# A change to a kernel

A Trainium2 kernel in raw Bass. Each change is traced through the code before it is run; then its result is given, and at the end why.

## The kernel

This version passes the check below. Lines that stand in the diff are not repeated here, as marked.

~~~python
from contextlib import ExitStack
import numpy as np
import concourse.bass as bass
from concourse import mybir
ALU = mybir.AluOpType
ACT = mybir.ActivationFunctionType
AX_X = mybir.AxisListType.X
F32 = mybir.dt.float32
F32R = mybir.dt.float32r
U32 = mybir.dt.uint32
P = 128
F = 32
D = 64
O = 128
H = O // 2
TB = 8
N = TB * D
Q = 4
FQ = F // Q
# ... lines 20 to 36 stand in the diff
        for part in range(2):
            for m in range(FQ):
                row_f[q * 32 + part * FQ + m] = q * FQ + m
    sel0 = np.zeros((P, C0, P), np.float32)
    for k in range(C0):
        for g in range(4):
            for i in range(F):
                shift = 16 if k == 4 else 4 * k + g
                sel0[row_f == (i + shift) % F, k, g * F + i] = 1.0
    sel1 = np.zeros((P, C1 // Q, P), np.float32)
    for c in range(C1 // Q):
        for j in range(2):
            sel1[(row_f >= 0) & (row_f % FQ == 2 * c + j), c, j * H:(j + 1) * H] = 1.0
    both = np.concatenate([sel0, sel1, np.eye(P, dtype=np.float32)[:, None, :]], axis=1)
    return np.ascontiguousarray(both.reshape(P, -1))
def dlrm_tower(nc, dense, ids, tables, Wt1, bt1, Wt2, bt2, Wt3, W0, b0, W1, b1, consts, out):
    B, ND = dense.shape
    TILES = B // TB
    BG = B // P
# ... lines 56 to 79 stand in the diff
        def pb(name, shape):
            return ctx.enter_context(nc.psum_tensor(name, shape, F32))
# ... lines 82 to 90 stand in the diff
        w0s = sb("w0s", [P, 20, F])
        w_hi = sb("w_hi", [P, C0 + C1, P], F32R)
        w_lo = sb("w_lo", [P, C0 + C1, P], F32R)
        b0_sb = sb("b0_sb", [P, 1])
        b1_sb = sb("b1_sb", [P, 1])
# ... lines 96 to 108 stand in the diff
        zA = sb("zA", [P, B])
        zB = sb("zB", [P, B])
        wtA = sb("wtA", [P, M1])
        wtB = sb("wtB", [P, M1])
        wt2 = sb("wt2", [P, K1, M2])
# ... lines 114 to 137 stand in the diff
        dense_t_done = sem("dense_t_done")
        hid_done = sem("hid_done")
        zeroed = sem("zeroed")
        parts_zeroed = sem("parts_zeroed")
        sel_done = sem("sel_done")
        w0s_done = sem("w0s_done")
        w1s_done = sem("w1s_done")
        transposed = sem("transposed")
        w_hi_done = sem("w_hi_done")
        w_lo_done = sem("w_lo_done")
        rem_w_done = sem("rem_w_done")
        dense_done = sem("dense_done")
        x_in = [sem(f"x_in{k}") for k in range(NBUF)]
        spread_done = sem("spread_done")
        mult_done = sem("mult_done")
        hi_done = sem("hi_done")
        pool_lo_done = sem("pool_lo_done")
        dve_lo_done = sem("dve_lo_done")
        prod_done = sem("prod_done")
        out0_read = sem("out0_read")
        out1_read = sem("out1_read")
        sum0_done = sem("sum0_done")
        sum1_done = sem("sum1_done")
        m1_done = sem("m1_done")
        h1_done = sem("h1_done")
        m2_done = sem("m2_done")
        h2_done = sem("h2_done")
        m3_done = sem("m3_done")
# ... lines 166 to 181 stand in the diff
        block = ctx.enter_context(nc.Block())
        @block.sync
        def _(sp):
            sp.dma_start(idx[:, :, :], ids.rearrange("(g p) f -> p g f", p=P)).then_inc(idx_in, 16)
            sp.dma_start(const[:, :, :], consts.rearrange("p (n m) -> p n m", m=P)).then_inc(c_in, 16)
            sp.dma_start(w0, W0).then_inc(w_in, 16)
            sp.dma_start(w1, W1.rearrange("o (h m) -> o h m", m=F)).then_inc(w_in, 16)
            sp.dma_start(b0_sb[:, :], b0.rearrange("(o a) -> o a", a=1)).then_inc(m_in, 16)
            sp.dma_start(b1_sb[:, :], b1.rearrange("(o a) -> o a", a=1)).then_inc(m_in, 16)
            sp.dma_start(dense_sb[:, :, :], dense.rearrange("(g p) n -> p g n", p=P)).then_inc(m_in, 16)
            sp.wait_ge(zeroed, 2)
            sp.dma_start(wtA[0:ND, :], Wt1[3 * H:3 * H + ND, :]).then_inc(m_in, 16)
            sp.dma_start(wtA[H:P, :], Wt1[0:H, :]).then_inc(m_in, 16)
            sp.dma_start(wtB[:, :], Wt1[H:3 * H, :]).then_inc(m_in, 16)
            sp.dma_start(wt2[:, :, :], Wt2.rearrange("(k p) n -> p k n", p=P)).then_inc(m_in, 16)
# ... lines 197 to 234 stand in the diff
            sp.wait_ge(y_out, 16)
        @block.gpsimd
        def _(pool):
# ... lines 238 to 275 stand in the diff
                if model:
# ... lines 277 to 297 stand in the diff
                act.wait_ge(m1_done, k + 1)
                nc.scalar.activation(h1[:, k, :], mlp1(k), ACT.Relu, bias=bt1_sb[:, k:k + 1]).then_inc(h1_done, 1)
            for k in range(K2):
                act.wait_ge(m2_done, k + 1)
                nc.scalar.activation(h2[:, k, :], mlp2(k), ACT.Relu, bias=bt2_sb[:, k:k + 1]).then_inc(h2_done, 1)
            act.wait_ge(m3_done, 1)
            nc.scalar.activation(y[:, :], mlp3, ACT.Copy).then_inc(y_done, 1)
        @block.vector
        def _(dve):
            nc.vector.memset(parts[:, :, :].bitcast(F32), 0.0).then_inc(parts_zeroed, 1)
            dve.wait_ge(w_in, 32)
            step = F + 1
            def run(at, n):
                return w0[:, at:at + step * (n - 1) + 1:step]
            nc.vector.tensor_copy(w0s[:, 0, :], run(0, F))
            for s in range(1, F // 2):
                nc.vector.tensor_tensor(w0s[:, s, 0:F - s], run(s, F - s), run(F * s, F - s), ALU.add)
                nc.vector.tensor_tensor(w0s[:, s, F - s:F], run(F * (F - s), s), run(F - s, s), ALU.add)
            for r in range(4):
# ... lines 317 to 379 stand in the diff
        def _(pe):
# ... lines 381 to 394 stand in the diff
            last.then_inc(dense_t_done, 1)
            pe.wait_ge(sel_done, 1)
# ... lines 397 to 424 stand in the diff
                    if not (layer == 0 and c == C0 - 1):
# ... lines 426 to 441 stand in the diff
            for k in range(K1):
                nc.tensor.matmul(mlp1(k), wtA[:, k * P:(k + 1) * P], zA[:, :], start=True, stop=False)
                nc.tensor.matmul(mlp1(k), wtB[:, k * P:(k + 1) * P], zB[:, :], start=False, stop=True).then_inc(m1_done, 1)
            for j in range(K2):
                for k in range(K1):
                    pe.wait_ge(h1_done, k + 1)
                    last = nc.tensor.matmul(mlp2(j), wt2[:, k, j * P:(j + 1) * P], h1[:, k, :], start=(k == 0), stop=(k == K1 - 1))
                last.then_inc(m2_done, 1)
            for k in range(K2):
                pe.wait_ge(h2_done, k + 1)
                last = nc.tensor.matmul(mlp3, wt3[:, k:k + 1], h2[:, k, :], start=(k == 0), stop=(k == K2 - 1))
            last.then_inc(m3_done, 1)
_INS = (["dense_ctx", "ids"] + [f"tbl_{f}" for f in range(F)]
        + ["W_top1", "b_top1", "W_top2", "b_top2", "W_top3", "L0_rec_W0", "L0_rec_b0", "L0_rec_W1", "L0_rec_b1"])
def kernel(**inputs):
    import numpy as _np
    import concourse.bacc as _bacc
    from concourse import mybir as _mybir
    from concourse.bass_utils import run_bass_kernel_spmd as _run
    nc = _bacc.Bacc("TRN2", target_bir_lowering=False, num_devices=1)
    arrays, aps = {}, []
    for name in _INS:
        a = _np.ascontiguousarray(inputs[name])
        arrays[f"in_{name}"] = a
        aps.append(nc.dram_tensor(f"in_{name}", a.shape, _mybir.dt.from_np(a.dtype), kind="ExternalInput").ap())
    c = constants()
    arrays["in_constants"] = c
    c_ap = nc.dram_tensor("in_constants", c.shape, _mybir.dt.from_np(c.dtype), kind="ExternalInput").ap()
    out = nc.dram_tensor("out", (inputs["ids"].shape[0], 1), _mybir.dt.float32, kind="ExternalOutput").ap()
    dlrm_tower(nc, aps[0], aps[1], aps[2:2 + F], *aps[2 + F:], c_ap, out)
    r = _run(nc, [arrays], core_ids=[0])
    return r.results[0]["out"]
~~~

## The check

Each version is built for the chip and then run in the instruction-level simulator with its race detector on. The run must end, and the outputs must be finite and agree with the reference within bounds. A version can fail by a data race, a semaphore race, a deadlock, NaN or inf, wrong values, a read of memory that it has not written, or a refusal by the build. The simulator fills memory that was never written with NaN and refuses most reads of bytes that still belong to an earlier tile.

## Change 1, to the kernel above

~~~diff
--- before.py
+++ after.py
@@ -20,17 +20,24 @@
 C0 = 5
 C1 = H * F // P
 NBUF = 4
-ZBUF = 4
-LAG = 3
-GMAX = 3
+PAIR = 2
+RING = 6
+ZRING = 4
+LAG = 4
+AHEAD = 2
 ORDER1 = [(n % Q) * (C1 // Q) + n // Q for n in range(C1)]
-SLOTS = [(0, [0, 1, 2]), (0, [3, 4])]
-for a, b in ((0, 3), (3, 6), (6, 9), (9, 12), (12, 14), (14, 16)):
-    SLOTS.append((1, ORDER1[a:b]))
+PAIRS1 = [ORDER1[a:a + PAIR] for a in range(0, C1, PAIR)]
+SLOTS = [
+    (0, [0, 1], "pool"), (0, [2, 3], "vector"), (1, PAIRS1[0], "pool"), (0, [4], "vector"),
+    (1, PAIRS1[1], "pool"), (1, PAIRS1[2], "pool"), (1, PAIRS1[3], "vector"), (1, PAIRS1[4], "pool"),
+    (1, PAIRS1[5], "pool"), (1, PAIRS1[6], "vector"), (1, PAIRS1[7], "pool"),
+]
 S = len(SLOTS)
-POOL_SHARE = [2, 1, 2, 2, 2, 2, 1, 1]
+FIRST0, LAST0, FIRST1, LAST1 = 0, 3, 2, S - 1
+BANKS = [0, 1, 2, 0, 2, 1, 0, 1, 2, 1, 2]
+POOL_SLOTS = [s for s in range(S) if SLOTS[s][2] == "pool"]
 def slots_of(i, tiles):
-    return [s for s in range(S) if (s >= 2 or i < tiles) and (s < 2 or i > 0)]
+    return [s for s in range(S) if (i > 0 if SLOTS[s][0] else i < tiles)]
 def constants():
     row_f = np.full(P, -1)
     for q in range(Q):
@@ -56,24 +63,32 @@
     M1, M2 = Wt1.shape[1], Wt2.shape[1]
     K1, K2 = M1 // P, M2 // P
     NC = C0 + C1 // Q + 1
+    PIECES = BG * Q
     x_dram = nc.dram_tensor("x_dram", (F, B, D), F32).ap()
     parts_dram = nc.dram_tensor("parts_dram", (Q, 2, FQ, B, D), F32).ap()
-    def group(i, s):
-        if isinstance(i, int) and i == 0:
-            return s
-        if isinstance(i, int) and i == TILES:
-            return S * i - S + s
-        return S * i + (s + 2 - S)
-    def residue(model, s, n):
-        edge = model in (0, TILES)
-        return (s if edge else s + 2) % n
     everything = [(i, s) for i in range(TILES + 1) for s in slots_of(i, TILES)]
+    def number(i, model, s, which=("pool", "vector")):
+        chosen = [g for g in everything if SLOTS[g[1]][2] in which]
+        per = sum(x[2] in which for x in SLOTS)
+        at = chosen.index((model, s))
+        return at if isinstance(i, int) else i * per + (at - model * per)
     def before(i, model, s, lag):
         at = everything.index((model, s)) - lag
-        if at < 0:
-            return None
+        return at_group(i, model, at) if at >= 0 else None
+    def at_group(i, model, at):
         mi, ms = everything[at]
         return i + (mi - model) if mi != model else i, mi, ms
+    def last_user(i, model, s, buffer):
+        for at in range(everything.index((model, s)) - 1, -1, -1):
+            if buffer(everything[at][1]) == buffer(s):
+                return at_group(i, model, at)
+        return None
+    def bank(s):
+        return BANKS[s]
+    def part_buffer(s):
+        return s % RING
+    def z_buffer(s):
+        return POOL_SLOTS.index(s) % ZRING if s in POOL_SLOTS else None
     with ExitStack() as ctx:
         def sb(name, shape, dt=F32):
             return ctx.enter_context(nc.sbuf_tensor(name, shape, dt))
@@ -82,9 +97,11 @@
         def sem(name):
             return ctx.enter_context(nc.semaphore(name))
         idx = sb("idx", [P, BG, F], mybir.dt.int32)
-        emb = sb("emb", [P, BG, F, D])
-        emb_hi = sb("emb_hi", [P, F, D], F32R)
-        emb_lo = sb("emb_lo", [P, F, D], F32R)
+        idx_now = sb("idx_now", [P, FQ], mybir.dt.int32)
+        EMB = Q + AHEAD
+        emb = sb("emb", [P, EMB, FQ, D])
+        emb_hi = sb("emb_hi", [P, EMB, FQ, D], F32R)
+        emb_lo = sb("emb_lo", [P, EMB, FQ, D], F32R)
         const = sb("const", [P, NC, P])
         sel = sb("sel", [P, NC - 1, P], F32R)
         ident = const[:, NC - 1, :]
@@ -96,13 +113,13 @@
         x4 = sb("x4", [P, NBUF, N])
         parts = sb("parts", [P, NBUF, N], F32R)
         hid = sb("hid", [P, NBUF, N])
-        z = sb("z", [P, ZBUF, GMAX, N])
+        z = sb("z", [P, ZRING, PAIR, N])
+        z_hi = sb("z_hi", [P, RING, PAIR, N], F32R)
+        z_lo = sb("z_lo", [P, RING, PAIR, N], F32R)
         z_flat = z[:, :, :, :].rearrange("p b k n -> p (b k n)")
         w0 = z_flat[:, 0:F * F]
         w1 = z_flat[:, F * F:F * F + H * F].rearrange("p (h m) -> p h m", m=F)
-        w1s = z_flat[:, F * F + H * F:F * F + 2 * H * F].rearrange("p (m h) -> p m h", h=H)
-        z_hi = sb("z_hi", [P, ZBUF, GMAX, N], F32R)
-        z_lo = sb("z_lo", [P, ZBUF, GMAX, N], F32R)
+        w1s = hid[:, :, :].rearrange("p b n -> p (b n)").rearrange("p (m h) -> p m h", h=H)
         direct0 = sb("direct0", [P, N])
         direct1 = sb("direct1", [P, N])
         dense_sb = sb("dense_sb", [P, BG, ND])
@@ -114,24 +131,29 @@
         wt3 = sb("wt3", [P, K2])
         bt1_sb = sb("bt1_sb", [P, K1])
         bt2_sb = sb("bt2_sb", [P, K2])
-        h1 = emb[:, 0, :, :].rearrange("p f d -> p (f d)").rearrange("p (k b) -> p k b", k=K1)
-        h2 = emb[:, 1, 0:K2 * B // D, :].rearrange("p f d -> p (f d)").rearrange("p (k b) -> p k b", k=K2)
+        emb_flat = emb[:, :, :, :].rearrange("p e f d -> p (e f d)")
+        h1 = emb_flat[:, 0:K1 * B].rearrange("p (k b) -> p k b", k=K1)
+        h2 = emb_flat[:, K1 * B:(K1 + K2) * B].rearrange("p (k b) -> p k b", k=K2)
         y = sb("y", [1, B])
-        spread = [pb("spread0", [P, GMAX, N]), pb("spread1", [P, GMAX, N])]
+        spread = [pb(f"spread{k}", [P, PAIR, N]) for k in range(3)]
         out0 = pb("out0", [P, N])
         out1 = pb("out1", [P, N])
-        mlp3 = spread[1][0:1, 1, :]
+        mlp3 = spread[2][0:1, 0, :]
+        WGROUP = 3
+        WGROUPS = (C0 + C1) // WGROUP
+        def w_bank(g):
+            return spread[g % 3][:, 0, 0:WGROUP * P].rearrange("p (c n) -> p c n", n=P)
         def mlp1(k):
-            return spread[k // GMAX][:, k % GMAX, :]
+            return spread[k // PAIR][:, k % PAIR, :]
         def mlp2(k):
             return (out0, out1)[k][:, :]
         idx_in = sem("idx_in")
-        gathered = [sem(f"gathered{g}") for g in range(BG)]
+        gathered = [sem(f"gathered{p}") for p in range(EMB)]
         cut_hi = sem("cut_hi")
         cut_lo = sem("cut_lo")
-        stored_x = sem("stored_x")
-        stored_hi = sem("stored_hi")
-        stored_lo = sem("stored_lo")
+        stored = sem("stored")
+        idx_copied = sem("idx_copied")
+        loop_gathered = sem("loop_gathered")
         w_in = sem("w_in")
         c_in = sem("c_in")
         m_in = sem("m_in")
@@ -166,16 +188,22 @@
         y_done = sem("y_done")
         y_out = sem("y_out")
         LOADS = 16 * (Q + Q)
+        STORES = 16 * 3
         FIRST, LAST = 2, TILES - 2
-        assert (LAST - FIRST) % NBUF == 0
+        TURNS = (LAST - FIRST) // NBUF
+        BUSY = PIECES - EMB
+        assert (LAST - FIRST) % NBUF == 0 and BUSY % Q == Q - AHEAD and AHEAD == 2
         def iterations(eng, body):
             for i in range(FIRST):
-                body(i, i)
-            with eng.Fori(0, (LAST - FIRST) // NBUF) as turn:
+                body(i, i, None)
+            with eng.Fori(0, BUSY) as turn:
                 for r in range(NBUF):
-                    body(turn * NBUF + (FIRST + r), FIRST + NBUF + r)
+                    body(turn * NBUF + (FIRST + r), FIRST + NBUF + r, turn if r == NBUF - 1 else None)
+            with eng.Fori(BUSY, TURNS) as turn:
+                for r in range(NBUF):
+                    body(turn * NBUF + (FIRST + r), FIRST + NBUF + r, None)
             for i in range(LAST, TILES + 1):
-                body(i, i)
+                body(i, i, None)
         def landed(i, model):
             first = model % NBUF
             return (i - (first - NBUF)) * (LOADS // NBUF)
@@ -197,38 +225,49 @@
             sp.dma_start(wt3[:, :], Wt3.rearrange("(k p) n -> p (k n)", p=P), allow_slow_non_contiguous=True).then_inc(m_in, 16)
             sp.dma_start(bt1_sb[:, :], bt1.rearrange("(k p) -> p k", p=P), allow_slow_non_contiguous=True).then_inc(m_in, 16)
             sp.dma_start(bt2_sb[:, :], bt2.rearrange("(k p) -> p k", p=P), allow_slow_non_contiguous=True).then_inc(m_in, 16)
-            for g in range(BG):
-                rows = slice(g * P, (g + 1) * P)
-                sp.wait_ge(gathered[g], 16 * F)
-                sp.dma_start(x_dram[:, rows, :].rearrange("f b d -> b f d"), emb[:, g, :, :]).then_inc(stored_x, 16)
-                for part, (src, cut, stored) in enumerate(((emb_hi, cut_hi, stored_hi), (emb_lo, cut_lo, stored_lo))):
-                    sp.wait_ge(cut, g + 1)
-                    for q in range(Q):
-                        sp.dma_start(parts_dram[q, part, :, rows, :].rearrange("m b d -> b m d"),
-                                     src[:, q * FQ:(q + 1) * FQ, :].bitcast(F32)).then_inc(stored, 16)
-            sp.wait_ge(parts_zeroed, 1)
-            sp.wait_ge(stored_x, 16 * BG)
-            sp.wait_ge(stored_hi, 16 * Q * BG)
-            sp.wait_ge(stored_lo, 16 * Q * BG)
+            def store_piece(e, g, q):
+                rows, fields = bass.ds(g * P, P), bass.ds(q * FQ, FQ)
+                sp.dma_start(x_dram[fields, rows, :].rearrange("f b d -> b f d"), emb[:, e, :, :]).then_inc(stored, 16)
+                for part, src in enumerate((emb_hi, emb_lo)):
+                    dst = parts_dram.rearrange("q r m b d -> (q r m) b d")[bass.ds(q * (2 * FQ) + part * FQ, FQ), rows, :]
+                    sp.dma_start(dst.rearrange("m b d -> b m d"), src[:, e, :, :].bitcast(F32)).then_inc(stored, 16)
+            def store_ahead(e):
+                sp.wait_ge(cut_lo, e + 1)
+                store_piece(e, e // Q, e % Q)
             x_cols = x_dram.rearrange("f b d -> f (b d)")
             p_cols = parts_dram.rearrange("q r m b d -> q (r m) (b d)")
             def load(i, model):
                 buf = model % NBUF
                 cols = bass.ds(i * N, N)
                 for q in range(Q):
+                    sp.dma_start(parts[q * 32:q * 32 + 2 * FQ, buf, :].bitcast(F32), p_cols[q, :, cols]).then_inc(x_in[buf], 16)
+                for q in range(Q):
                     sp.dma_start(x4[q * 32:q * 32 + F, buf, :], x_cols[:, cols]).then_inc(x_in[buf], 16)
-                    sp.dma_start(parts[q * 32:q * 32 + 2 * FQ, buf, :].bitcast(F32), p_cols[q, :, cols]).then_inc(x_in[buf], 16)
+            for e in range(Q):
+                store_ahead(e)
+            sp.wait_ge(parts_zeroed, 1)
+            sp.wait_ge(stored, STORES * Q)
             for i in range(NBUF):
                 load(i, i)
+            for e in range(Q, EMB):
+                store_ahead(e)
+            sp.wait_ge(stored, STORES * EMB)
             def body(i, model):
-                if 0 < model <= TILES - NBUF:
-                    sp.wait_ge(spread_done, group(i, S - 1) + 1)
-                    load(i + (NBUF - 1), model + NBUF - 1)
+                sp.wait_ge(spread_done, number(i, model, LAST1) + 1)
+                load(i + (NBUF - 1), model + NBUF - 1)
             body(1, 1)
-            with sp.Fori(0, (LAST - FIRST) // NBUF - 1) as turn:
+            with sp.Fori(0, BUSY) as turn:
+                piece = turn + EMB
+                g, q = sp.snap(piece // Q), sp.snap(piece % Q)
                 for r in range(NBUF):
                     body(turn * NBUF + (FIRST + r), FIRST + NBUF + r)
-            for i in range(LAST - NBUF, TILES):
+                sp.wait_ge(cut_lo, piece + 1)
+                store_piece(0, g, q)
+                sp.wait_ge(stored, STORES * (piece + 1))
+            with sp.Fori(BUSY, TURNS - 1) as turn:
+                for r in range(NBUF):
+                    body(turn * NBUF + (FIRST + r), FIRST + NBUF + r)
+            for i in range(LAST - NBUF, TILES - NBUF + 1):
                 body(i, i)
             sp.wait_ge(y_done, 1)
             sp.dma_start(out.rearrange("(a b) n -> a (b n)", a=1), y[:, :]).then_inc(y_out, 16)
@@ -238,38 +277,66 @@
             nc.gpsimd.memset(wtA[:, :], 0.0).then_inc(zeroed, 1)
             nc.gpsimd.memset(zA[:, :], 0.0).then_inc(zeroed, 1)
             pool.wait_ge(idx_in, 16)
-            for g in range(BG):
-                for f in range(F):
+            for e in range(EMB):
+                for f in range(FQ):
+                    field = e % Q * FQ + f
                     pool.indirect_dma_start(
-                        emb[:, g, f, :], None, tables[f],
-                        bass.IndirectOffsetOnAxis(ap=idx[:, g, f:f + 1].bitcast(U32), axis=0),
-                    ).then_inc(gathered[g], 16)
-            def body(i, model):
+                        emb[:, e, f, :], None, tables[field],
+                        bass.IndirectOffsetOnAxis(ap=idx[:, e // Q, field:field + 1].bitcast(U32), axis=0),
+                    ).then_inc(gathered[e], 16)
+            def body(i, model, between=()):
+                between = list(between)
                 for s in slots_of(model, TILES):
-                    n, buf = group(i, s), residue(model, s, ZBUF)
-                    k = POOL_SHARE[s]
-                    pool.wait_ge(hi_done, n + 1)
-                    nc.gpsimd.tensor_tensor(z_lo[:, buf, 0:k, :], z[:, buf, 0:k, :],
-                                            z_hi[:, buf, 0:k, :].bitcast(F32), ALU.subtract).then_inc(pool_lo_done, 1)
-            iterations(pool, body)
+                    if s in POOL_SLOTS:
+                        pool.wait_ge(hi_done, number(i, model, s) + 1)
+                        buf = part_buffer(s)
+                        nc.gpsimd.tensor_tensor(z_lo[:, buf, :, :], z[:, z_buffer(s), :, :],
+                                                z_hi[:, buf, :, :].bitcast(F32), ALU.subtract).then_inc(pool_lo_done, 1)
+                        if between:
+                            between.pop(0)()
+            def busy_turn(turn, k, g):
+                q = (k + AHEAD) % Q
+                def fetch_indices():
+                    pool.wait_ge(stored, STORES * (turn + EMB))
+                    nc.gpsimd.tensor_copy(idx_now[:, :], idx[:, g, q * FQ:(q + 1) * FQ]).then_inc(idx_copied, 1)
+                    pool.wait_ge(idx_copied, turn + 1)
+                def gather(f):
+                    pool.indirect_dma_start(
+                        emb[:, 0, f, :], None, tables[q * FQ + f],
+                        bass.IndirectOffsetOnAxis(ap=idx_now[:, f:f + 1].bitcast(U32), axis=0),
+                    ).then_inc(loop_gathered, 16)
+                steps = [fetch_indices] + [lambda f=f: gather(f) for f in range(FQ)]
+                for r in range(NBUF):
+                    body(turn * NBUF + (FIRST + r), FIRST + NBUF + r, steps[3 * r:3 * r + 3])
+            for i in range(FIRST):
+                body(i, i)
+            with pool.Fori(0, BUSY // Q) as v:
+                for k in range(Q):
+                    busy_turn(v * Q + k, k, bass.ds(v + (1 + (k >= Q - AHEAD)), 1))
+            for k in range(BUSY % Q):
+                busy_turn(BUSY // Q * Q + k, k, BG - 1)
+            with pool.Fori(BUSY, TURNS) as turn:
+                for r in range(NBUF):
+                    body(turn * NBUF + (FIRST + r), FIRST + NBUF + r)
+            for i in range(LAST, TILES + 1):
+                body(i, i)
         @block.scalar
         def _(act):
             act.wait_ge(w_in, 32)
             nc.scalar.activation(w1s.rearrange("p m h -> p h m"), w1, ACT.Copy).then_inc(w1s_done, 1)
             act.wait_ge(c_in, 16)
             nc.scalar.activation(sel[:, :, :], const[:, 0:NC - 1, :], ACT.Copy).then_inc(sel_done, 1)
-            for c in range(0, C0 + C1, GMAX):
-                act.wait_ge(transposed, c // GMAX + 1)
-                nc.scalar.activation(w_hi[:, c:c + GMAX, :], spread[c // GMAX % 2][:, :, 0:P], ACT.Copy).then_inc(w_hi_done, 1)
-            for g in range(BG):
-                act.wait_ge(gathered[g], 16 * F)
-                if g:
-                    act.wait_ge(stored_hi, 16 * Q * g)
-                    act.wait_ge(cut_lo, g)
-                nc.scalar.activation(emb_hi[:, :, :], emb[:, g, :, :], ACT.Copy).then_inc(cut_hi, 1)
+            for g in range(WGROUPS):
+                act.wait_ge(transposed, g + 1)
+                nc.scalar.activation(w_hi[:, g * WGROUP:(g + 1) * WGROUP, :], w_bank(g), ACT.Copy).then_inc(w_hi_done, 1)
+            def cut(e):
+                nc.scalar.activation(emb_hi[:, e, :, :], emb[:, e, :, :], ACT.Copy).then_inc(cut_hi, 1)
+            for e in range(Q):
+                act.wait_ge(gathered[e], 16 * FQ)
+                cut(e)
             act.wait_ge(m_in, 16 * 10)
             def evacuate0(i, model):
-                act.wait_ge(prod_done, group(i, 1) + 1)
+                act.wait_ge(prod_done, number(i, model, LAST0) + 1)
                 buf = model % NBUF
                 nc.scalar.activation(hid[0:H, buf, :], out0[0:H, :], ACT.Relu, bias=b0_sb[0:H, :])
                 nc.scalar.activation(hid[H:P, buf, :], out0[0:H, :], ACT.Relu, bias=b0_sb[0:H, :]).then_inc(hid_done, 1)
@@ -277,21 +344,32 @@
                     act.wait_ge(sum0_done, i)
                 nc.scalar.activation(direct0[H:P, :], out0[H:P, :], ACT.Relu, bias=b0_sb[H:P, :]).then_inc(out0_read, 1)
             def evacuate1(t, model):
-                act.wait_ge(prod_done, group(t + 1, S - 1) + 1)
+                act.wait_ge(prod_done, number(t + 1, model + 1, LAST1) + 1)
                 if model:
                     act.wait_ge(sum1_done, t)
                 nc.scalar.activation(direct1[:, :], out1[:, :], ACT.Relu, bias=b1_sb[:, :]).then_inc(out1_read, 1)
-            def body(i, model):
+            def body(i, model, turn):
                 for s in slots_of(model, TILES):
-                    n, buf, k = group(i, s), residue(model, s, ZBUF), len(SLOTS[s][1])
-                    act.wait_ge(mult_done, n + 1)
-                    if before(i, model, s, ZBUF):
-                        act.wait_ge(prod_done, n + (1 - ZBUF))
-                    nc.scalar.activation(z_hi[:, buf, 0:k, :], z[:, buf, 0:k, :], ACT.Copy).then_inc(hi_done, 1)
-                    if s == (1 if model == 0 else 5) and model < TILES:
+                    k, on_pool = len(SLOTS[s][1]), s in POOL_SLOTS
+                    act.wait_ge(mult_done, number(i, model, s) + 1)
+                    if (old := last_user(i, model, s, part_buffer)):
+                        act.wait_ge(prod_done, number(*old) + 1)
+                    src = z[:, z_buffer(s), 0:k, :] if on_pool else spread[bank(s)][:, 0:k, :]
+                    nc.scalar.activation(z_hi[:, part_buffer(s), 0:k, :], src, ACT.Copy).then_inc(hi_done, 1)
+                    if (model, s) == (1, 1):
+                        evacuate0(0, 0)
+                    if s == 8 and 0 < model < TILES:
                         evacuate0(i, model)
-                    if s == (5 if model == TILES else 3) and model >= 2:
+                    if s == (7 if model == TILES else 4) and model >= 2:
                         evacuate1(i - 2, model - 2)
+                    if (model, s) == (1, 6):
+                        for e in range(Q, EMB):
+                            act.wait_ge(gathered[e], 16 * FQ)
+                            cut(e)
+                    if s == 6 and turn is not None:
+                        act.wait_ge(loop_gathered, 16 * FQ * (turn + 1))
+                        act.wait_ge(stored, STORES * (turn + EMB))
+                        cut(0)
             iterations(act, body)
             evacuate1(TILES - 1, TILES - 1)
             for k in range(K1):
@@ -317,63 +395,69 @@
                 nc.vector.tensor_copy(w0s[:, 16 + r, 0:F // 2], run(F // 2, F // 2))
                 last = nc.vector.tensor_copy(w0s[:, 16 + r, F // 2:F], run(F * (F // 2), F // 2))
             last.then_inc(w0s_done, 1)
-            for c in range(0, C0 + C1, GMAX):
-                dve.wait_ge(w_hi_done, c // GMAX + 1)
-                nc.vector.tensor_tensor(w_lo[:, c:c + GMAX, :], spread[c // GMAX % 2][:, :, 0:P],
-                                        w_hi[:, c:c + GMAX, :].bitcast(F32), ALU.subtract).then_inc(w_lo_done, 1)
-            dve.wait_ge(w_lo_done, (C0 + C1) // GMAX)
+            for g in range(WGROUPS):
+                dve.wait_ge(w_hi_done, g + 1)
+                part = slice(g * WGROUP, (g + 1) * WGROUP)
+                nc.vector.tensor_tensor(w_lo[:, part, :], w_bank(g), w_hi[:, part, :].bitcast(F32), ALU.subtract).then_inc(w_lo_done, 1)
+            dve.wait_ge(w_lo_done, WGROUPS)
             for a in (F, 3 * F):
                 last = nc.vector.tensor_copy(w_hi[a:a + F, C0 - 1, :], w_lo[a:a + F, C0 - 1, :])
             last.then_inc(rem_w_done, 1)
             dve.wait_ge(zeroed, 2)
             dve.wait_ge(dense_t_done, 1)
             nc.vector.tensor_copy(zA[0:ND, :], out0[0:ND, :]).then_inc(dense_done, 1)
-            for g in range(BG):
-                dve.wait_ge(cut_hi, g + 1)
-                if g:
-                    dve.wait_ge(stored_lo, 16 * Q * g)
-                nc.vector.tensor_tensor(emb_lo[:, :, :], emb[:, g, :, :], emb_hi[:, :, :].bitcast(F32),
+            def cut(e, number):
+                dve.wait_ge(cut_hi, number + 1)
+                nc.vector.tensor_tensor(emb_lo[:, e, :, :], emb[:, e, :, :], emb_hi[:, e, :, :].bitcast(F32),
                                         ALU.subtract).then_inc(cut_lo, 1)
+            for e in range(Q):
+                cut(e, e)
             def low_parts(i, model, s):
-                n, buf, k = group(i, s), residue(model, s, ZBUF), len(SLOTS[s][1])
-                a = POOL_SHARE[s]
-                dve.wait_ge(hi_done, n + 1)
-                if s == 1:
-                    nc.vector.tensor_tensor(z_hi[H:P, buf, 1, :], z[H:P, buf, 1, :], z_hi[H:P, buf, 1, :].bitcast(F32),
+                buf, src = part_buffer(s), spread[bank(s)]
+                dve.wait_ge(hi_done, number(i, model, s) + 1)
+                if SLOTS[s][1] == [C0 - 1]:
+                    nc.vector.tensor_tensor(z_hi[H:P, buf, 0, :], src[H:P, 0, :], z_hi[H:P, buf, 0, :].bitcast(F32),
                                             ALU.subtract).then_inc(dve_lo_done, 1)
                 else:
-                    nc.vector.tensor_tensor(z_lo[:, buf, a:k, :], z[:, buf, a:k, :], z_hi[:, buf, a:k, :].bitcast(F32),
+                    nc.vector.tensor_tensor(z_lo[:, buf, :, :], src[:, :, :], z_hi[:, buf, :, :].bitcast(F32),
                                             ALU.subtract).then_inc(dve_lo_done, 1)
             def sum_over_d(dst, src, i, done):
                 nc.vector.tensor_reduce(dst[:, bass.ds(i * TB, TB)], src.rearrange("p (b d) -> p b d", d=D),
                                         AX_X, ALU.add).then_inc(done, 1)
-            def body(i, model):
+            def body(i, model, turn):
                 for s in slots_of(model, TILES):
-                    n, buf, k = group(i, s), residue(model, s, ZBUF), len(SLOTS[s][1])
-                    layer = SLOTS[s][0]
-                    dve.wait_ge(spread_done, n + 1)
-                    if layer == 0 and s == 0:
+                    layer, k = SLOTS[s][0], len(SLOTS[s][1])
+                    dve.wait_ge(spread_done, number(i, model, s) + 1)
+                    if s == FIRST0:
                         dve.wait_ge(x_in[model % NBUF], landed(i, model))
-                    if s == 2:
+                    if s == FIRST1:
                         dve.wait_ge(hid_done, i)
-                    if before(i, model, s, ZBUF):
-                        dve.wait_ge(pool_lo_done, n + (1 - ZBUF))
+                    dst = spread[bank(s)][:, 0:k, :]
+                    if s in POOL_SLOTS:
+                        dst = z[:, z_buffer(s), 0:k, :]
+                        if (old := last_user(i, model, s, z_buffer)):
+                            dve.wait_ge(pool_lo_done, number(*old, ("pool",)) + 1)
                     factor = x4[:, model % NBUF, :] if layer == 0 else hid[:, (model - 1) % NBUF, :]
-                    nc.vector.tensor_tensor(z[:, buf, 0:k, :], spread[s % 2][:, 0:k, :],
+                    nc.vector.tensor_tensor(dst, spread[bank(s)][:, 0:k, :],
                                             factor.unsqueeze(1).broadcast_to([P, k, N]), ALU.mult).then_inc(mult_done, 1)
-                    if (one := before(i, model, s, 1)):
-                        low_parts(*one)
-                    if s == 7 and 0 < model < TILES:
+                    old = before(i, model, s, 1)
+                    if old and old[2] not in POOL_SLOTS:
+                        low_parts(*old)
+                    if s == LAST1 and 0 < model < TILES:
                         dve.wait_ge(out0_read, i + 1)
                         sum_over_d(zA[H:P, :], direct0[H:P, :], i, sum0_done)
-                    if s == 3 and model == 1:
+                    if (model, s) == (1, 5):
                         dve.wait_ge(out0_read, 1)
                         sum_over_d(zA[H:P, :], direct0[H:P, :], 0, sum0_done)
-                    if s == (7 if model == TILES else 5) and model >= 2:
+                    if s == (9 if model == TILES else 7) and model >= 2:
                         dve.wait_ge(out1_read, i - 1)
                         sum_over_d(zB, direct1[:, :], i - 2, sum1_done)
+                    if (model, s) == (1, 8):
+                        for e in range(Q, EMB):
+                            cut(e, e)
+                    if s == 8 and turn is not None:
+                        cut(0, turn + EMB)
             iterations(dve, body)
-            low_parts(TILES, TILES, S - 1)
             dve.wait_ge(out1_read, TILES)
             sum_over_d(zB, direct1[:, :], TILES - 1, sum1_done)
         @block.tensor
@@ -381,14 +465,14 @@
             pe.wait_ge(c_in, 16)
             pe.wait_ge(w0s_done, 1)
             pe.wait_ge(w1s_done, 1)
-            for c in range(C0 + C1):
-                at = c // GMAX
-                if c % GMAX == 0 and at >= 2:
-                    pe.wait_ge(w_lo_done, at - 1)
-                src = w0s[:, 4 * c:4 * c + 4, :] if c < C0 else w1s[:, 2 * (c - C0):2 * (c - C0) + 2, :]
-                last = nc.tensor.transpose(spread[at % 2][:, c % GMAX, 0:P], src, ident)
-                if c % GMAX == GMAX - 1:
-                    last.then_inc(transposed, 1)
+            for g in range(WGROUPS):
+                if g >= 3:
+                    pe.wait_ge(w_lo_done, g - 2)
+                for k in range(WGROUP):
+                    c = g * WGROUP + k
+                    src = w0s[:, 4 * c:4 * c + 4, :] if c < C0 else w1s[:, 2 * (c - C0):2 * (c - C0) + 2, :]
+                    last = nc.tensor.transpose(w_bank(g)[:, k, :], src, ident)
+                last.then_inc(transposed, 1)
             pe.wait_ge(m_in, 16 * 10)
             for g in range(BG):
                 last = nc.tensor.transpose(out0[0:ND, g * P:(g + 1) * P], dense_sb[:, g, :], ident)
@@ -397,28 +481,30 @@
             pe.wait_ge(rem_w_done, 1)
             pe.wait_ge(dense_done, 1)
             def spread_group(i, model, s):
-                layer, chunks = SLOTS[s]
-                if s == 0:
+                layer, chunks, _ = SLOTS[s]
+                if s == FIRST0:
                     pe.wait_ge(x_in[model % NBUF], landed(i, model))
-                if before(i, model, s, 2):
-                    pe.wait_ge(mult_done, group(i, s) - 1)
+                if (old := last_user(i, model, s, bank)):
+                    if old[2] in POOL_SLOTS:
+                        pe.wait_ge(mult_done, number(*old) + 1)
+                    else:
+                        pe.wait_ge(dve_lo_done, number(*old, ("vector",)) + 1)
                 for at, c in enumerate(chunks):
                     if layer == 0:
                         w, x = sel[:, c, :], parts[:, model % NBUF, :]
                     else:
                         q, buf = c // (C1 // Q), (model - 1) % NBUF
                         w, x = sel[32 * q:32 * q + 32, C0 + c % (C1 // Q), :], parts[32 * q:32 * q + 32, buf, :]
-                    last = nc.tensor.matmul(spread[s % 2][:, at, :], w, x, start=True, stop=True)
+                    last = nc.tensor.matmul(spread[bank(s)][:, at, :], w, x, start=True, stop=True)
                 last.then_inc(spread_done, 1)
             def products(i, model, s):
-                layer, chunks = SLOTS[s]
-                buf, base, out_bank = residue(model, s, ZBUF), (0, C0)[layer], (out0, out1)[layer]
-                if s == 0 and model > 0:
+                layer, chunks, kind = SLOTS[s]
+                buf, base, out_bank = part_buffer(s), (0, C0)[layer], (out0, out1)[layer]
+                if s == FIRST0 and model > 0:
                     pe.wait_ge(out0_read, i)
-                if s == 2 and model > 1:
+                if s == FIRST1 and model > 1:
                     pe.wait_ge(out1_read, i - 1)
-                pe.wait_ge(pool_lo_done, group(i, s) + 1)
-                pe.wait_ge(dve_lo_done, group(i, s) + 1)
+                pe.wait_ge(pool_lo_done if kind == "pool" else dve_lo_done, number(i, model, s, (kind,)) + 1)
                 passes = []
                 for at, c in enumerate(chunks):
                     passes.append((w_hi[:, base + c, :], z_hi[:, buf, at, :]))
@@ -426,16 +512,16 @@
                         passes.append((w_lo[:, base + c, :], z_hi[:, buf, at, :]))
                         passes.append((w_hi[:, base + c, :], z_lo[:, buf, at, :]))
                 for m, (w, x) in enumerate(passes):
-                    last = nc.tensor.matmul(out_bank[:, :], w, x, start=(s in (0, 2) and m == 0),
-                                            stop=(s in (1, 7) and m == len(passes) - 1))
+                    last = nc.tensor.matmul(out_bank[:, :], w, x, start=(s in (FIRST0, FIRST1) and m == 0),
+                                            stop=(s in (LAST0, LAST1) and m == len(passes) - 1))
                 last.then_inc(prod_done, 1)
-            def body(i, model):
+            def body(i, model, turn):
                 for s in slots_of(model, TILES):
                     spread_group(i, model, s)
                     if (old := before(i, model, s, LAG)):
                         products(*old)
             iterations(pe, body)
-            for s in range(S - LAG, S):
+            for _, s in everything[-LAG:]:
                 products(TILES, TILES, s)
             pe.wait_ge(sum0_done, TILES)
             pe.wait_ge(sum1_done, TILES)
~~~

### Trace

1. Hunks in diff order.
 - Constants: groups of `PAIR = 2`, rings `RING = 6` and `ZRING = 4`, `LAG = 4`, eleven `SLOTS` each marked pool or vector, a `BANKS` table, a new `slots_of`.
 - Helpers: `number`, `before`, `at_group`, `last_user`, `bank`, `part_buffer`, `z_buffer`.
 - SBUF: `idx_now`; smaller `emb`; larger `emb_hi`/`emb_lo`; reshaped `z`, `z_hi`, `z_lo`; `w1s` moved into `hid`.
 - PSUM: three `spread` pairs; `mlp1`, `mlp3`, `w_bank` move.
 - Semaphores: `stored`, `idx_copied`, `loop_gathered`.
 - `iterations` is split into busy turns and plain turns.
 - sync: piecewise stores, new load order.
 - gpsimd: pool slots only, gathers inside the loop.
 - scalar: source of `z_hi` is `z` or PSUM; cuts are interleaved.
 - vector: vector slots multiply in place in PSUM; `low_parts` runs one slot late for vector slots.
 - tensor: transposes in `w_bank`, per-bank waits, per-kind product waits.

2. Sizes. The old `h1` view holds F·D = 2048 values, which fits K1 = 4 and B = 512, giving BG = 4, TILES = 64, PIECES = 16, EMB = 6, BUSY = 10, TURNS = 15. The assert holds: 60 % 4 = 0 and 10 % 4 = 2 = Q − AHEAD. `emb_flat` has 6·8·64 = 3072 values. `h1` takes 2048 and `h2` takes 1024 for K2 = 2, an exact fit. PSUM is 3·2 + 2 = 8 banks of 2 KiB, all that exist. SBUF shrinks: `emb` goes from 32768 to 12288 bytes a partition, `z` from 24576 to 16384, `emb_hi` and `emb_lo` grow by 4096 each, `z_hi` and `z_lo` stay at 24576. No space problem.

3. Aliases. Does `w1s` in `hid` get overwritten early? `hid` is first written by `evacuate0`, after `prod_done`, which follows the transposes that read `w1s` on TensorE; the Trainium skill's tensor-engine page states that matmuls complete in program order. `w0` and `w1` take 3072 of the 4096 values of `z`; the first write of `z` waits `spread_done`, which comes after `pe.wait_ge(w0s_done, 1)` and `pe.wait_ge(w1s_done, 1)`. Closed by those two waits.

4. Weight groups. WGROUPS = 21 / 3 = 7. At g = 3 `pe.wait_ge(w_lo_done, 1)` frees `spread[0]`, and at g = 6 it waits for 4. The first `spread_group` comes after `rem_w_done`, which VectorE raises only after `w_lo_done` reached 7. ScalarE's read is covered because each `w_lo` waits `w_hi_done`. No overlap here.

5. First loads. Pieces 0 to 3 cover rows 0..127 for all fields. `stored` must reach 48·4 = 192, and only those four pieces' twelve DMAs have been issued by then, so the total is exact. Tiles 0 to 3 lie in these rows. `parts_zeroed` orders the memset before the loads. The data for the first tiles arrives.

6. New operands. A vector slot's multiply has one PSUM input (`spread`) and one SBUF input (`factor`), and writes fp32 PSUM, legal on VectorE. `low_parts` also has a single PSUM input. GpSimd's subtractions and its index copy touch only `z`, `z_hi`, `z_lo`, `idx` and `idx_now`, none in PSUM. With a `bass.ds(..., 1)` index, the source of the `idx_now` copy may keep a size-1 dimension that `idx_now[:, :]` lacks; the printed lines do not tell whether the builder objects. That remains a small chance of refusal.

7. Rings in a middle trip. `part_buffer`: slot 0 follows slot 6 of the previous tile, a distance of 5. ScalarE waits that group's `prod_done`; its products are issued after the spread at distance 4, so the wait can be met. POOL_SLOTS = [0, 2, 4, 5, 7, 8, 10] give z buffers 0, 1, 2, 3, 0, 1, 2; VectorE waits `pool_lo_done` of the last user, and that pool subtraction itself waited `hi_done`, covering ScalarE's read.

8. Banks in a middle trip. Question: can the spread right after a vector slot need that vector slot's bank? A vector slot's low part is emitted only after the multiply of the next group: `old = before(i, model, s, 1)` then `low_parts(*old)`. Banks are 0,1,2,0,2,1,0,1,2,1,2 and the vector slots are 1, 3, 6, 9. Slot 1 (bank 1) is followed by slot 2 (bank 2), slot 3 (bank 0) by slot 4 (bank 2), slot 6 (bank 0) by slot 7 (bank 1), slot 9 (bank 1) by slot 10 (bank 2). Every successor uses another bank, so full tiles are clear.

9. The first tile is not full. `slots_of(0, 64)` keeps only layer 0: slots 0, 1, 3. So `everything` begins (0,0), (0,1), (0,3), (1,0), (1,1). Here vector slot 3 is followed by slot 0 of tile 1, and `BANKS[3]` = `BANKS[0]` = 0.

10. TensorE at (1,0). `last_user(1, 1, 0, bank)` begins at position 2, finds (0,3) with bank 0 and returns it. Slot 3 is not in `POOL_SLOTS`, so the wait is `pe.wait_ge(dve_lo_done, number(*old, ("vector",)) + 1)`. The vector list starts (0,1), (0,3); the index is 1, so the wait is for `dve_lo_done` ≥ 2. It stands before the matmuls whose last one raises `spread_done` to 4.

11. VectorE by hand.
 - (0,0): multiply into `z`; no older group.
 - (0,1): multiply; the older group is (0,0), a pool slot, nothing.
 - (0,3): waits `spread_done` ≥ 3, multiplies; the older group is (0,1), so `low_parts` raises `dve_lo_done` to 1.
 - (1,0): `dve.wait_ge(spread_done, number(i, model, s) + 1)` with number 3, so ≥ 4, and only after this multiply comes `low_parts` for (0,3), which would raise `dve_lo_done` to 2.

12. Does anything else break the circle? `dve_lo_done` is raised only in `low_parts`, and nothing else in the vector body calls it between tile 0 and tile 1. `spread_done` is raised only in `spread_group`. TensorE at (1,0) needs 2 while holding back the fourth spread; VectorE needs the fourth spread before giving the second low part. Both streams are in order, so the circle holds on any schedule.

13. Other engines then stop too: sync waits `cut_lo` ≥ 5, but ScalarE's cut of piece 4 is only at (1,6). At the other edge, (64,2) uses bank 2, last used by (63,10), a pool slot freed by `mult_done`; the tail is sound. Removing the final `low_parts` call is sound because slot 10 is a pool slot.

14. Weighing. The wait cycle of steps 9 to 12 is certain and met early, before the first product group. Nothing earlier in steps 3 to 7 shows a race or unwritten read. Only an objection of the builder to the `idx_now` copy could come ahead. The forecast is a deadlock between TensorE and VectorE at group (1,0).

Verdict before the run: it deadlocks (chance of passing: 3 in 100).

### Result

The version deadlocked.

~~~text
DeadlockException: Deadlock detected!
simulate(): machine quiescent with 47 timeline(s) still parked — deadlock:
  core 0 I-118: parked on SemWait { wait: SyncWait { sync_type: semaphore, id: 108, ant_name: Some("cut_lo"), wait_mode: sem_ge_imm, wait_value: Some(5), wait_reg: None }, receive_overhead_ns: 0 }
  core 0 I-1681: parked on SemWait { wait: SyncWait { sync_type: semaphore, id: 132, ant_name: Some("mult_done"), wait_mode: sem_ge_imm, wait_value: Some(4), wait_reg: None }, receive_overhead_ns: 4 }
  core 0 I-2508: parked on SemWait { wait: SyncWait { sync_type: semaphore, id: 131, ant_name: Some("spread_done"), wait_mode: sem_ge_imm, wait_value: Some(4), wait_reg: None }, receive_overhead_ns: 11 }
  core 0 I-3514: parked on SemWait { wait: SyncWait { sync_type: semaphore, id: 135, ant_name: Some("dve_lo_done"), wait_mode: sem_ge_imm, wait_value: Some(2), wait_reg: None }, receive_overhead_ns: 29 }
~~~

## Trying a fix

Step 10 with step 11 found it: TensorE is parked on `dve_lo_done` ≥ 2 before the fourth spread, VectorE on `spread_done` ≥ 4 before the low part of (0,3). ScalarE's `mult_done` ≥ 4 and sync's `cut_lo` ≥ 5 follow from that circle.

~~~diff
--- before.py
+++ after.py
@@ -428,4 +428,10 @@
                 for s in slots_of(model, TILES):
                     layer, k = SLOTS[s][0], len(SLOTS[s][1])
+                    late = before(i, model, s, 1)
+                    if late and late[2] in POOL_SLOTS:
+                        late = None
+                    if late and bank(late[2]) == bank(s):
+                        low_parts(*late)
+                        late = None
                     dve.wait_ge(spread_done, number(i, model, s) + 1)
                     if s == FIRST0:
@@ -441,7 +447,6 @@
                     nc.vector.tensor_tensor(dst, spread[bank(s)][:, 0:k, :],
                                             factor.unsqueeze(1).broadcast_to([P, k, N]), ALU.mult).then_inc(mult_done, 1)
-                    old = before(i, model, s, 1)
-                    if old and old[2] not in POOL_SLOTS:
-                        low_parts(*old)
+                    if late:
+                        low_parts(*late)
                     if s == LAST1 and 0 < model < TILES:
                         dve.wait_ge(out0_read, i + 1)
~~~

Only (1,0) meets the new condition. There the low part of (0,3) needs `hi_done` 3, which ScalarE gives after `mult_done` 3, so TensorE gets its 2 and the order of counts stays. Moving slot 3 to bank 2 instead would make spread (1,3) wait for multiply (1,2), which needs `hid_done` and hence the products of (0,3). No space is added. The remaining risk is a fault in the busy loop or tail that the early stop hid. Chance of passing: 88 in 100.

The patched version failed with a data race.

~~~text
RaceCondition: Single-core race (core 0)
WRITE(z_lo) without proper synchronization with prior op READ(z_lo) which is PE instruction #2722, but this WRITE is only synchronized with PE instructions through #2719.
Prior Instruction I-4204 :  PE Matmult out=[dt.float32@out1_set:[[512, 128], [1, 512]]] in=[dt.float32r@z_lo_set:[[6144, 128], [1, 512]], dt.float32r@w_hi_set+1792:[[2688, 128], [1, 128]]] start_tensor_calc=False stop_tensor_calc=False tile_size=(128, 128) tile_position=(0, 0) 
Current Instruction I-1311 :  PL TensorTensor wait:S[hi_done]>=59 out=[dt.float32r@z_lo_set:[[6144, 128], [1, 1024]]] in=[dt.float32@z_set:[[4096, 128], [1, 1024]], dt.float32@z_hi_set:[[6144, 128], [1, 1024]]] op=AluOpType.subtract  update:S[pool_lo_done]++1
~~~

### A second try, on top of the first

The first fault is gone: the run reaches a second one that it hid. GpSimd alone unrolls the two busy turns left by `BUSY % Q`, calling `busy_turn(BUSY // Q * Q + k, ...)` with integers, likely from tile 34 on, by the sizes of step 2. There `number` gets an integer `i` = 34 with `model` 6 and returns the bare index: 3 + 5·11 = 58, hence `hi_done` ≥ 59. The group needs 34·11 − 8 + 1 = 367. The wait is long met, so the subtraction writes `z_lo` buffer 0 while TensorE still reads it for chunk 9 (`w_hi` + 1792) of slot 6, tile 33, #2722. `number` has to shift by `i - model` for integers too. Mending it there covers every slot of both turns; where `i` equals `model` nothing changes.

~~~diff
--- before.py
+++ after.py
@@ -72,5 +72,5 @@
         per = sum(x[2] in which for x in SLOTS)
         at = chosen.index((model, s))
-        return at if isinstance(i, int) else i * per + (at - model * per)
+        return i * per + (at - model * per)
     def before(i, model, s, lag):
         at = everything.index((model, s)) - lag
~~~

With the shift, GpSimd at tile 34 waits for `hi_done` ≥ 367, which follows the multiply and spread of that group, and so TensorE's reads of slot 6 of tile 33. Expression indices used this formula already, and the first and last tiles have `i` equal to `model`. No count of increments changes. Indices for pieces 14 and 15 come from group 3 with q = 2 and 3, as the stores expect. What remains is a fault in the later turns or the tail. Chance of passing: 90 in 100.

The patched version passed the check.

The run confirms both repairs together: the cycle at (1,0) is gone, and so is the race on `z_lo`. Both patches cure their faults; the version was not run on a chip. At (1,0) the low part now precedes the multiply; it could also be issued directly after the multiply of (0,3). The first patch alone failed. The second alone was not run; it would leave the cycle at (1,0) in place. The tile that the second try calls likely is borne out by the message: counting TensorE's transposes and matmuls in the order of the code, with the sizes of step 2, #2722 is the third product of slot 6 of tile 33.

## Why change 1 failed

The deciding rule lies in the code: each engine runs its waits in program order, so an instruction that frees a PSUM bank must not stand behind a wait for work that needs that bank. Before the change the low parts were also one slot late, but the multiply wrote `z`, and TensorE waited only for `pe.wait_ge(mult_done, group(i, s) - 1)`. A chip would hang too: the debugging page of the Trainium skill lists unsatisfiable semaphore waits as a cause.

The second fault breaks another rule. A wait for at least a count orders nothing that comes after that count, so the number must follow the real tile. In `number`, an integer `i` was taken to equal `model`, which the remaining busy turns do not keep. The old `group` took only tile 0 and tile `TILES` as special and otherwise computed `S * i + (s + 2 - S)`, for integers as well, so its counts followed `i`.

The trace in hindsight. Step 9 found the edge, and steps 10 to 12 closed the cycle with the right values. Step 13 also gave the value for `cut_lo`.

Step 7 is too broad where it rests the reuse of a ring on the pool subtraction having waited `hi_done`. In `busy_turn(BUSY // Q * Q + k, k, BG - 1)` the tile is an integer that differs from `model`, and that wait was for a value long since reached. The trace missed this second fault, which lay behind the deadlock; step 14 weighed only a refusal by the builder as another risk. The values B = 512, K1 = 4 and K2 = 2 in step 2 are assumptions, as the shapes are not printed.

The doubt in step 6 about the `idx_now` copy is settled: the version was built and reached the simulator. The busy turns were first reached with the cycle removed, and the version with both patches ran them to the end.

To carry over. When a PSUM bank is released by an instruction that is issued one group late, check at each shortened first or last tile, not only within a full tile, that the next group in the real order does not reuse that bank, or that the release is issued before the wait for that group. Where a helper turns a tile into a count, try it also in the unrolled remainder of a loop, where the tile is an integer but not the model tile.
